# A change to a kernel

A Trainium2 kernel in Tile for eight cores. Each change is traced through the code before it is run; then its result is given, and at the end why.

## The reference

~~~python
import numpy as np
import jax
import jax.numpy as jnp
def _softmax(x, axis=-1):
    return jax.nn.softmax(x, axis=axis)
def _gelu(x):
    return jax.nn.gelu(x, approximate=True)
def _silu(x):
    return jax.nn.silu(x)
def _sigmoid(x):
    return jax.nn.sigmoid(x)
def _layernorm(x, axis=-1, eps=1e-05):
    m = jnp.mean(x, axis=axis, keepdims=True)
    v = jnp.var(x, axis=axis, keepdims=True)
    return (x - m) / jnp.sqrt(v + eps)
def _scatter_add(tgt, idx, src, axis=0):
    return tgt.at[idx].add(src)
def _segment_sum(src, seg, n):
    return jax.ops.segment_sum(src, seg, n)
kernel_name = 'mk_cond_resid_d2_seqx_r2_10ffca'
def setup_float32(seed: int=0):
    np.random.seed(seed)
    _w = jnp.asarray
    def _rec_inputs():
        import jax
        import jax.numpy as jnp
        _rk = jax.random.key(0)
        x = -7.109e-05 + 0.9999 * jax.random.normal(jax.random.fold_in(_rk, 1), (8, 1024, 512), jnp.float32)
        _lenS = 1024 - jax.random.randint(jax.random.fold_in(_rk, 7), (8,), 0, max(1, 1024 // 4) + 1, jnp.int32)
        _lenS2 = 1024 - jax.random.randint(jax.random.fold_in(_rk, 8), (8,), 0, max(1, 1024 // 4) + 1, jnp.int32)
        cond_1024 = -0.00356592 + 0.997978 * jax.random.normal(jax.random.fold_in(_rk, 11), (8, 512), jnp.float32)
        return (x, cond_1024)
    x, cond_1024 = _rec_inputs()
    def _L0_cond_setup():
        import jax, jax.numpy as jnp
        import numpy as np
        import math
        N, T, D, H = (128, 256, 512, 512)
        key = jax.random.key(0)
        k1, k2, k3, k4 = jax.random.split(key, 4)
        x = jax.random.normal(k1, (N, T, D), dtype=jnp.float32)
        h0 = jax.random.normal(k2, (N, H), dtype=jnp.float32)
        Wx = jax.random.normal(k3, (D, H), dtype=jnp.float32) / math.sqrt(D)
        Wh = jax.random.normal(k4, (H, H), dtype=jnp.float32) / math.sqrt(H)
        b = jnp.zeros((H,), dtype=jnp.float32)
        return {'x': x, 'h0': h0, 'Wx': Wx, 'Wh': Wh, 'b': b}
    _L0_cond_all = _L0_cond_setup()
    _L0_cond_in = {k: v for k, v in _L0_cond_all.items() if k in ('Wx', 'Wh', 'b')}
    del _L0_cond_all
    def _L1_cond_setup():
        import jax, jax.numpy as jnp
        import numpy as np
        N, T, D, H = (128, 256, 512, 512)
        key = jax.random.key(0)
        k1, k2, k3, k4 = jax.random.split(key, 4)
        x = jax.random.normal(k1, (N, T, D), dtype=jnp.float32)
        h0 = jax.random.normal(k2, (N, H), dtype=jnp.float32)
        Wx = jax.random.normal(k3, (D, H), dtype=jnp.float32) / np.sqrt(D)
        Wh = jax.random.normal(k4, (H, H), dtype=jnp.float32) / np.sqrt(H)
        b = jnp.zeros((H,), dtype=jnp.float32)
        return {'x': x, 'h0': h0, 'Wx': Wx, 'Wh': Wh, 'b': b}
    _L1_cond_all = _L1_cond_setup()
    _L1_cond_in = {k: v for k, v in _L1_cond_all.items() if k in ('Wx', 'Wh', 'b')}
    del _L1_cond_all
    return {'x': x, 'cond_1024': cond_1024, 'L0_cond_Wx': _L0_cond_in['Wx'], 'L0_cond_Wh': _L0_cond_in['Wh'], 'L0_cond_b': _L0_cond_in['b'], 'L1_cond_Wx': _L1_cond_in['Wx'], 'L1_cond_Wh': _L1_cond_in['Wh'], 'L1_cond_b': _L1_cond_in['b']}
def reference_float32(x, cond_1024, L0_cond_Wx, L0_cond_Wh, L0_cond_b, L1_cond_Wx, L1_cond_Wh, L1_cond_b):
    import jax
    import jax.numpy as jnp
    def _L0_cond_ref(x, h0, Wx, Wh, b):
        import jax, jax.numpy as jnp
        import numpy as np
        import math
        N, T, D, H = (128, 256, 512, 512)
        xW = jnp.einsum('ntd,dh->nth', x, Wx) + b
        def step(h_prev, xw_t):
            h_next = jnp.tanh(h_prev @ Wh + xw_t)
            return (h_next, h_next)
        _, hs = jax.lax.scan(step, h0, jnp.swapaxes(xW, 0, 1))
        return jnp.swapaxes(hs, 0, 1)
    def _L1_cond_ref(x, h0, Wx, Wh, b):
        import jax, jax.numpy as jnp
        import numpy as np
        N, T, D, H = (128, 256, 512, 512)
        xW = jnp.einsum('ntd,dh->tnh', x, Wx) + b
        def step(h, xw_t):
            h_next = jnp.tanh(h @ Wh + xw_t)
            return (h_next, h_next)
        _, hs = jax.lax.scan(step, h0, xW)
        return jnp.swapaxes(hs, 0, 1)
    x = x + _L0_cond_ref(x, cond_1024, L0_cond_Wx, L0_cond_Wh, L0_cond_b)
    x = x + _L1_cond_ref(x, cond_1024, L1_cond_Wx, L1_cond_Wh, L1_cond_b)
    return x
_drawn_inputs = setup_float32
def setup_float32(seed=0):
    import zlib
    import numpy as np
    out = dict(_drawn_inputs(seed))
    spreads = {'L0_cond_b': (0.0, 0.1), 'L1_cond_b': (0.0, 0.1)}
    factors = {}
    for name, (base, spread) in spreads.items():
        noise = np.random.default_rng([zlib.crc32(name.encode()), seed]).standard_normal(out[name].shape)
        drawn = base * np.exp(spread * noise) if base else spread * noise
        out[name] = jnp.asarray(drawn.astype(out[name].dtype))
    for name, factor in factors.items():
        out[name] = (out[name] * factor).astype(out[name].dtype)
    return out
def setup_inputs():
    return {k: jnp.asarray(v).astype(jnp.bfloat16) for k, v in setup_float32(0).items()}
def reference(**inputs):
    out = reference_float32(**{k: v.astype(jnp.float32) for k, v in inputs.items()})
    return jax.tree.map(lambda v: v.astype(jnp.bfloat16), out)
~~~

## The kernel

This version passes the check below.

~~~python
import concourse.bass as bass
import concourse.tile as tile
from concourse import mybir
from concourse.libnrt import PhysicalAddress, get_dma_mask_from_physical, logical_to_physical_core_id
from concourse.masks import make_identity
BF = mybir.dt.bfloat16
F32 = mybir.dt.float32
AF = mybir.ActivationFunctionType
ALU = mybir.AluOpType
ET = mybir.EngineType
T = 1024
D = 512
K = 4
L = 22
C = (T + L - 1) // L
NP = L // 2
CL = T - (C - 1) * L
WARM = (14, 13)
WARMUPS = 6
MO = 66
TOL = D * 2.0 ** -16
W2 = WARM[1]
ORDER = list(range(W2, L)) + list(range(W2))
def input_shard_spec():
    return {
        "x": (("core_a", "core_b", "hbm"), None, None),
        "cond_1024": (("core_a", "core_b", "hbm"), None),
    }
def cols(j):
    return C if j < CL else C - 1
def kernel(tc, ins, outs):
    nc = tc.nc
    x = ins["x"][0]
    out = outs[0][:, :, :]
    import contextlib
    st = contextlib.ExitStack()
    with st:
        pool = st.enter_context(tc.sbuf_pool(name="sb", bufs=1))
        wpool = st.enter_context(tc.sbuf_pool(name="warm", bufs=2))
        ps_chain = st.enter_context(tc.psum_pool(name="psc", bufs=1))
        ps_xw = st.enter_context(tc.psum_pool(name="psx", bufs=2))
        ps_tr = st.enter_context(tc.psum_pool(name="pst", bufs=2))
        rows = pool.tile([2 * C, NP, D], BF, name="rows")
        xs = [rows[:, i] for i in range(NP)]
        rows1 = pool.tile([C, NP, D], BF, name="rows1")
        own = [(rows[0:C] if j % 2 == 0 else rows1[:])[:, j // 2] for j in range(L)]
        wx = [pool.tile([128, K, D], BF, name=f"wx{l}") for l in range(2)]
        wht = pool.tile([128, 2, K, D], BF, name="wh")
        wh = [wht[:, l] for l in range(2)]
        bT = [pool.tile([128, K], BF, name=f"b{l}") for l in range(2)]
        h0T = pool.tile([128, K], BF, name="h0T")
        def load_x(engs, i, m=1):
            n = cols(2 * i)
            for jj in range(2):
                src = bass.AP(x.tensor, x.offset + (2 * i + jj) * D, [[L * D, n], [2 * D, m], [1, D]])
                engs[jj].dma_start(out=rows[jj * C:jj * C + n, i:i + m], in_=src)
        def load_w(eng, t, name, ks=range(K)):
            src = ins[name].rearrange("(k p) h -> p k h", p=128)
            ks = list(ks)
            eng.dma_start(out=t[:, ks[0]:ks[-1] + 1], in_=src[:, ks[0]:ks[-1] + 1])
        seq = [L - WARM[0] + s for s in range(WARM[0])] + list(range(L - WARM[0]))
        pairs = []
        for j in seq:
            if j // 2 not in pairs:
                pairs.append(j // 2)
        warmer = pool.tile([128, 512], BF, name="warmer")
        ident = pool.tile([128, 128], BF, name="ident")
        ones = pool.tile([128, 128], BF, name="ones")
        nc.vector.memset(warmer[:], 0.0)
        for i in [p for p in pairs if cols(2 * p) < C]:
            nc.vector.memset(rows[:, i], 0.0)
        nc.vector.memset(ones[:], 1.0)
        make_identity(nc, ident[:])
        with tc.manual_schedule(engines={ET.SP, ET.Activation}):
            load_x([nc.sync, nc.scalar], pairs[0])
            load_w(nc.sync, wx[0], "L0_cond_Wx")
            load_x([nc.sync, nc.scalar], pairs[1])
            load_w(nc.scalar, wh[0], "L0_cond_Wh")
            for i, m in ((6, 1), (7, 1), (8, 3), (0, 4)):
                load_x([nc.sync, nc.sync], i, m)
            with nc.allow_non_contiguous_dma(reason="state and bias columns"):
                nc.sync.dma_start(out=h0T[:], in_=ins["cond_1024"][0].rearrange("(k p) -> p k", p=128))
                nc.sync.dma_start(out=bT[1][:], in_=ins["L1_cond_b"].rearrange("(k p) -> p k", p=128))
            load_w(nc.sync, wx[1], "L1_cond_Wx")
            load_w(nc.sync, wh[1], "L1_cond_Wh")
        with nc.allow_non_contiguous_dma(reason="bias columns"):
            nc.gpsimd.dma_start(out=bT[0][:], in_=ins["L0_cond_b"].rearrange("(k p) -> p k", p=128))
        xTt = pool.tile([128, NP, K, 2, C], BF, name="xT")
        xT = [xTt[:, i] for i in range(NP)]
        x2f = pool.tile([128, NP * K * 2 * C + MO], BF, name="x2T")
        nc.gpsimd.memset(x2f[:, NP * K * 2 * C:], 0.0)
        x2Tt = x2f[:, 0:NP * K * 2 * C].rearrange("p (i k j c) -> p i k j c", i=NP, k=K, j=2)
        x2T = [x2Tt[:, i] for i in range(NP)]
        xwt = pool.tile([128, 2, L, K, C], F32, name="xw")
        xw = [[xwt[:, l, j] for j in range(L)] for l in range(2)]
        hTt = pool.tile([128, 2, NP, K, 2, C], BF, name="hT")
        hT = [[hTt[:, l, i] for i in range(NP)] for l in range(2)]
        wend = [pool.tile([128, K, C - l], BF, name=f"wend{l}") for l in range(2)]
        okl = pool.tile([128, 2], F32, name="okl")
        ok_mine = pool.tile([128, 1], F32, name="ok_mine")
        ok_all = pool.tile([128, 8, 1], F32, name="ok_all")
        ok_i = pool.tile([128, 1], mybir.dt.int32, name="ok_i")
        big = pool.tile([2 * C, 7, NP, D], BF, name="big")
        chain = [[ps_chain.tile([128, K, 128], F32, name=f"ch{l}{q}")[:, :, 0:C] for q in range(2)] for l in range(2)]
        def busy(n):
            for _ in range(n):
                pw = ps_xw.tile([128, 512], F32, name="pw", tag="pxw")
                nc.tensor.matmul(pw[:], lhsT=warmer[:, :128], rhs=warmer[:], start=True, stop=True)
        pts = {}
        def transposes(i, half):
            if half == 0:
                pts[i] = ps_tr.tile([128, K, 2 * C], BF, name="ptr", tag="pt")
            pt = pts[i]
            for m in (2 * half, 2 * half + 1):
                nc.tensor.transpose(pt[:, m, :], xs[i][:, m * 128:(m + 1) * 128], ident[0:2 * C, 0:2 * C])
            if half == 1:
                nc.vector.tensor_copy(xT[i].rearrange("p k j c -> p k (j c)"), pt[:])
        def xw_unit(l, j, direct=None):
            src = (xT if l == 0 else x2T)[j // 2]
            p = ps_xw.tile([128, K, 128], F32, name="pxw", tag="pxw")
            for m in range(K):
                for k in range(K):
                    nc.tensor.matmul(p[:, m, 0:C], lhsT=wx[l][:, k, m * 128:(m + 1) * 128],
                                     rhs=src[:, k, j % 2], start=(k == 0), stop=(k == K - 1))
            if direct is not None:
                nc.vector.tensor_tensor(out=chain[l][direct % 2][:, :, 1:C], in0=p[:, :, 0:C - 1],
                                        in1=bT[l][:].unsqueeze(2).to_broadcast([128, K, C - 1]), op=ALU.add)
            nc.vector.tensor_tensor(out=xw[l][j], in0=p[:, :, 0:C],
                                    in1=bT[l][:].unsqueeze(2).to_broadcast([128, K, C]), op=ALU.add)
        def add_out(j):
            i, jj = j // 2, j % 2
            n = C - 1 if j >= W2 else C
            nc.vector.tensor_tensor(out=x2T[i][:, :, jj, 0:n], in0=x2T[i][:, :, jj, 0:n], in1=hT[1][i][:, :, jj, 0:n],
                                    op=ALU.add)
        def out_rows_unit(j):
            p = ps_tr.tile([128, D], BF, name="pout", tag="pt")
            for m in range(K):
                o = ((j // 2 * K + m) * 2 + j % 2) * C
                nc.tensor.transpose(p[0:MO, m * 128:(m + 1) * 128], x2f[:, o:o + MO], ident[:])
            return p[0:C]
        state = {}
        def place(l, s):
            if l == 0:
                return (L - WARM[0] + s, 0, C - 1) if s < WARM[0] else (s - WARM[0], 0, C)
            return (s, 0, C - 1) if s < L else (s - L, 1, C)
        def seed(l, s):
            j, a, b = place(l, s)
            lo = 1 if l == 0 and s < WARM[0] else 0
            nc.vector.tensor_copy(chain[l][s % 2][:, :, lo:lo + b - a], xw[l][j][:, :, a:b])
        def step(l, s):
            W = WARM[l]
            j, a, b = place(l, s)
            lo = 1 if l == 0 and s < W else 0
            hi = lo + b - a
            bank = chain[l][s % 2]
            if l == 0 and s < W - 1:
                dst = wpool.tile([128, K, C], BF, name="hw", tag="hw")[:, :, lo:hi]
            elif s == W - 1:
                dst = wend[l][:, :, lo:hi]
            else:
                dst = hT[l][j // 2][:, :, j % 2, a:b]
            if l == 0 and s == 0:
                nc.scalar.activation(dst, xw[0][j][:, :, a:b], AF.Tanh)
            else:
                if l == 1 and s == 0:
                    prev, n = h0T[:].unsqueeze(2), 1
                else:
                    prev, n = state[l], hi - lo
                for m in range(K):
                    for k in range(K):
                        nc.tensor.matmul(bank[:, m, lo:lo + n], lhsT=wh[l][:, k, m * 128:(m + 1) * 128],
                                         rhs=prev[:, k], start=False, stop=(k == K - 1), skip_group_check=True)
                nc.scalar.activation(dst, bank[:, :, lo:hi], AF.Tanh)
            if l == 0 and s == W - 1:
                dst = wend[0][:, :, 0:C]
            state[l] = dst
        dchk = [pool.tile([128, K, C - 1 - l], F32, name=f"d{l}") for l in range(2)]
        dsq = [pool.tile([128, K, C - 1 - l], BF, name=f"dd{l}") for l in range(2)]
        def check_diff(l):
            end = hT[0][NP - 1][:, :, 1, 0:C - 1] if l == 0 else hT[1][(W2 - 1) // 2][:, :, (W2 - 1) % 2, 1:C - 1]
            nc.vector.tensor_tensor(out=dchk[l][:], in0=end, in1=wend[l][:, :, 1:C - l], op=ALU.subtract)
        def check_square(l):
            nc.vector.tensor_tensor(out=dsq[l][:], in0=dchk[l][:], in1=dchk[l][:], op=ALU.mult)
        def check_sum(l):
            n = C - 1 - l
            p = ps_tr.tile([128, n], F32, name="pchk", tag="pt")
            for k in range(K):
                nc.tensor.matmul(p[:], lhsT=ones[:], rhs=dsq[l][:, k], start=(k == 0), stop=(k == K - 1))
            le = pool.tile([128, n], F32, name=f"le{l}")
            nc.vector.tensor_scalar(le[:], p[:], TOL, None, op0=ALU.is_le)
            nc.vector.tensor_reduce(out=okl[:, l:l + 1], in_=le[:], axis=mybir.AxisListType.X, op=ALU.min)
        def add_x2(j):
            i, jj = j // 2, j % 2
            nc.vector.tensor_tensor(out=x2T[i][:, :, jj], in0=xT[i][:, :, jj], in1=hT[0][i][:, :, jj], op=ALU.add)
        S1, S2 = WARM[0] + L, WARM[1] + L
        with tc.manual_schedule(engines={ET.PE, ET.Activation, ET.DVE}):
            busy(WARMUPS)
            transposes(pairs[0], 0)
            transposes(pairs[0], 1)
            for l in range(2):
                for q in range(2):
                    nc.tensor.matmul(chain[l][q], lhsT=warmer[:, :128], start=True, stop=True, skip_group_check=True,
                                     rhs=warmer[:, :K * C].rearrange("p (a b) -> p a b", a=K))
            busy(1)
            xw_unit(0, seq[0])
            step(0, 0)
            transposes(pairs[1], 0)
            transposes(pairs[1], 1)
            xw_unit(0, seq[1], direct=1)
            xw_unit(0, seq[2], direct=2)
            def outputs(t):
                if t > W2:
                    p = out_rows_unit(ORDER[t - 1 - W2])
                if t >= W2:
                    add_out(ORDER[t - W2])
                if t > W2:
                    nc.vector.tensor_copy(own[ORDER[t - 1 - W2]], p)
            for s in range(1, S1):
                j = s - WARM[0]
                step(0, s)
                if s == 1:
                    transposes(pairs[2], 0)
                    transposes(pairs[2], 1)
                if s + 2 < L:
                    xw_unit(0, seq[s + 2])
                if j >= 1:
                    xw_unit(1, j - 1)
                if j >= 0:
                    add_x2(j)
                if j >= 1:
                    seed(1, j - 1)
                if s + 2 < S1:
                    seed(0, s + 2)
                if s == 2:
                    transposes(pairs[3], 0)
                    transposes(pairs[3], 1)
                elif s > 2 and (s + 5) // 2 < NP:
                    transposes(pairs[(s + 5) // 2], 1 - s % 2)
                if s == 4:
                    nc.gpsimd.tensor_copy(wend[0][:, :, 0:1], h0T[:].unsqueeze(2))
                if j >= 2:
                    step(1, j - 2)
                    if j - 2 == W2:
                        nc.vector.tensor_copy(hT[1][(W2 - 1) // 2][:, :, (W2 - 1) % 2, 0:1], wend[1][:, :, 0:1])
                    outputs(j - 2)
            xw_unit(1, L - 1)
            for t in range(L - 2, S2):
                step(1, t)
                outputs(t)
                if t == L - 2:
                    seed(1, t + 1)
                if t + 2 < S2:
                    seed(1, t + 2)
                if t == L + 2:
                    check_diff(0)
                elif t == L + 3:
                    check_square(0)
                elif t == L + 4:
                    check_sum(0)
            p = out_rows_unit(ORDER[-1])
            nc.vector.tensor_copy(own[ORDER[-1]], p)
            check_diff(1)
            check_square(1)
            check_sum(1)
            nc.vector.tensor_tensor(out=ok_mine[:], in0=okl[:, 0:1], in1=okl[:, 1:2], op=ALU.min)
        def out_rows(j, r):
            return bass.AP(out.tensor, out.offset + (r[0] * T + j) * D, [[L * D, cols(j)], [T * D, len(r)], [1, D]])
        def out_own(i, m, jj):
            return bass.AP(out.tensor, out.offset + (2 * i + jj) * D, [[L * D, cols(2 * i)], [2 * D, m], [1, D]])
        with tc.collective(replica_groups=[list(range(8))], shared_outs=[big[:], ok_all[:]], sems=L + 1) as cc:
            for arm in tc.SwitchCoreId([ET.Pool, ET.SP], n=512):
                rank = arm.logical % 8
                if rank == 0:
                    cc.wait_entry_barrier(synchronizes=[big[:]])
                    inc = 0
                    for r in range(1, 8):
                        src = logical_to_physical_core_id(arm.logical + r, arm.node_id_4)
                        mask = get_dma_mask_from_physical(src, arm.pa.phys)
                        inc += bin(mask).count("1")
                    def send_own(i0, m, jj):
                        n = cols(2 * i0 + jj)
                        nc.sync.dma_start(out=out_own(i0, m, jj), in_=(rows1 if jj else rows)[0:n, i0:i0 + m])
                    groups = {3: (0, 2), 7: (2, 2), 11: (4, 2)}
                    for j in ORDER:
                        if j >= W2 - 1:
                            send_own(j // 2, 1, j % 2)
                        p0 = (j % 2) * C
                        src = big[p0:p0 + C, :, j // 2, :]
                        cc.wait_inc(cc.sems[j], inc, acquire=[src])
                        nc.sync.dma_start(out=out_rows(j, range(1, 8)), in_=src[0:cols(j)])
                        if j in groups:
                            for jj in range(2):
                                send_own(*groups[j], jj)
                else:
                    dst = logical_to_physical_core_id(arm.logical - rank, arm.node_id_4)
                    pa = PhysicalAddress.from_phys(dst, arm.node_id_4)
                    mask = get_dma_mask_from_physical(arm.pa.phys, dst)
                    for j in ORDER:
                        p0 = (j % 2) * C
                        cc.remote_dma(big[p0:p0 + C, rank - 1, j // 2, :], own[j], remote_sem=cc.sems[j], pid=pa.pnc,
                                      routing_id=pa.rid, dma_engine_mask=mask)
            inc = cc.remote_dma_broadcast_einops(ok_all[:], ok_mine[:], remote_sem=cc.sems[L], repeat="R p f -> S p R f")
            cc.wait_inc(cc.sems[L], inc, acquire=[ok_all[:]])
        okm = pool.tile([128, 1], F32, name="okm")
        nc.vector.tensor_reduce(out=okm[:], in_=ok_all[:, :, 0], axis=mybir.AxisListType.X, op=ALU.min)
        nc.vector.tensor_copy(ok_i[:], okm[:])
        ok = nc.values_load(ok_i[0:1, 0:1], min_val=0, max_val=1,
                            skip_runtime_bounds_check_because="an integer made from 0.0 or 1.0")
        with tc.If(ok == 0):
            hb = [pool.tile([128, K], BF, name=f"hb{n}") for n in range(2)]
            pre = pool.tile([128, K], F32, name="pre")
            seqx = pool.tile([128, K], F32, name="seqx")
            nc.vector.tensor_copy(x2Tt, xTt[:])
            with tc.For_i(0, 2, 1) as l:
                nc.vector.tensor_copy(hb[0][:], h0T[:])
                with tc.For_i(0, C, 1) as c:
                    with tc.For_i(0, NP, 1) as i:
                        for jj in range(2):
                            p = ps_tr.tile([128, K], F32, name="pseq", tag="pt")
                            for m in range(K):
                                for k in range(K):
                                    nc.tensor.matmul(p[:, m:m + 1], lhsT=wht[:, bass.ds(l, 1), k, m * 128:(m + 1) * 128].squeeze(1),
                                                     rhs=hb[jj][:, k:k + 1], start=(k == 0), stop=(k == K - 1))
                            nc.vector.tensor_copy(
                                seqx[:].unsqueeze(1),
                                xwt[:, bass.ds(l, 1), bass.ds(2 * i + jj, 1), :, bass.ds(c, 1)].squeeze(4).squeeze(1))
                            nc.vector.tensor_tensor(out=pre[:], in0=p[:], in1=seqx[:], op=ALU.add)
                            nc.scalar.activation(hb[1 - jj][:], pre[:], AF.Tanh)
                            nc.vector.tensor_copy(hTt[:, bass.ds(l, 1), bass.ds(i, 1), :, jj, bass.ds(c, 1)].squeeze(4).squeeze(1),
                                                  hb[1 - jj][:].unsqueeze(1))
                nc.vector.tensor_tensor(out=x2Tt, in0=x2Tt, in1=hTt[:, bass.ds(l, 1)].squeeze(1), op=ALU.add)
                with tc.For_i(0, NP, 1) as i:
                    p = ps_xw.tile([128, K, 128], F32, name="pxwf", tag="pxw")
                    for m in range(K):
                        for k in range(K):
                            nc.tensor.matmul(p[:, m, 0:2 * C], lhsT=wx[1][:, k, m * 128:(m + 1) * 128],
                                             rhs=x2Tt[:, bass.ds(i, 1), k].rearrange("p i j c -> p (i j c)"),
                                             start=(k == 0), stop=(k == K - 1))
                    nc.vector.tensor_tensor(
                        out=xwt[:, 1, bass.ds(2 * i, 2)].rearrange("p j k c -> p k j c"),
                        in0=p[:, :, 0:2 * C].rearrange("p k (j c) -> p k j c", j=2),
                        in1=bT[1][:].unsqueeze(2).unsqueeze(3).to_broadcast([128, K, 2, C]), op=ALU.add)
            with tc.For_i(0, NP, 1) as i:
                p = ps_tr.tile([128, D], BF, name="poutf", tag="pt")[0:2 * C]
                for m in range(K):
                    nc.tensor.transpose(p[:, m * 128:(m + 1) * 128],
                                        x2Tt[:, bass.ds(i, 1), m].rearrange("p i j c -> p (i j c)"), ident[:])
                nc.vector.tensor_copy(rows[:, bass.ds(i, 1)].squeeze(1), p)
            for i0, n in ((0, 4), (4, 4), (8, 3)):
                fb = big[:].rearrange("p r i d -> p (r i d)")[:, 0:8 * n * D].rearrange("p (r f) -> p r f", r=8)
                mine = rows[:, i0:i0 + n].rearrange("p i d -> p (i d)")
                with tc.collective(replica_groups=[list(range(8))], shared_outs=[fb], sems=1) as cf:
                    inc = cf.remote_dma_broadcast_einops(fb, mine, remote_sem=cf.sems[0], repeat="R p f -> S p R f")
                    cf.wait_inc(cf.sems[0], inc, acquire=[fb])
                for j in range(2 * i0, 2 * (i0 + n)):
                    p0 = (j % 2) * C
                    src = fb[p0:p0 + cols(j), :, (j // 2 - i0) * D:(j // 2 - i0 + 1) * D]
                    nc.gpsimd.dma_start(out=out_rows(j, range(8)), in_=src)
~~~

## The check

Each version is built for the chip and then run in the instruction-level simulator with its race detector on. The run must end, and the outputs must be finite and agree with the reference within bounds. A version can fail by a data race, a semaphore race, a deadlock, NaN or inf, wrong values, a read of memory that it has not written, or a refusal by the build. The simulator fills memory that was never written with NaN and refuses most reads of bytes that still belong to an earlier tile. Tile gives a tile its slot at its first write; tiles of one tag take their slots in the order in which the code first writes them, while other ready work may be reordered; a deadlock over slots is found when the kernel is built.

## Change 1, to the kernel above

~~~diff
--- before.py
+++ after.py
@@ -17,10 +17,10 @@
 CL = T - (C - 1) * L
 WARM = (14, 13)
 WARMUPS = 6
-MO = 66
 TOL = D * 2.0 ** -16
 W2 = WARM[1]
 ORDER = list(range(W2, L)) + list(range(W2))
+GROUPS = [(W2,)] + [(j, j + 1) for j in list(range(W2 + 1, L, 2)) + list(range(0, W2 - 1, 2))] + [(W2 - 1,)]
 def input_shard_spec():
     return {
         "x": (("core_a", "core_b", "hbm"), None, None),
@@ -42,8 +42,6 @@
         ps_tr = st.enter_context(tc.psum_pool(name="pst", bufs=2))
         rows = pool.tile([2 * C, NP, D], BF, name="rows")
         xs = [rows[:, i] for i in range(NP)]
-        rows1 = pool.tile([C, NP, D], BF, name="rows1")
-        own = [(rows[0:C] if j % 2 == 0 else rows1[:])[:, j // 2] for j in range(L)]
         wx = [pool.tile([128, K, D], BF, name=f"wx{l}") for l in range(2)]
         wht = pool.tile([128, 2, K, D], BF, name="wh")
         wh = [wht[:, l] for l in range(2)]
@@ -87,9 +85,7 @@
             nc.gpsimd.dma_start(out=bT[0][:], in_=ins["L0_cond_b"].rearrange("(k p) -> p k", p=128))
         xTt = pool.tile([128, NP, K, 2, C], BF, name="xT")
         xT = [xTt[:, i] for i in range(NP)]
-        x2f = pool.tile([128, NP * K * 2 * C + MO], BF, name="x2T")
-        nc.gpsimd.memset(x2f[:, NP * K * 2 * C:], 0.0)
-        x2Tt = x2f[:, 0:NP * K * 2 * C].rearrange("p (i k j c) -> p i k j c", i=NP, k=K, j=2)
+        x2Tt = pool.tile([128, NP, K, 2, C], BF, name="x2T")
         x2T = [x2Tt[:, i] for i in range(NP)]
         xwt = pool.tile([128, 2, L, K, C], F32, name="xw")
         xw = [[xwt[:, l, j] for j in range(L)] for l in range(2)]
@@ -127,17 +123,20 @@
                                         in1=bT[l][:].unsqueeze(2).to_broadcast([128, K, C - 1]), op=ALU.add)
             nc.vector.tensor_tensor(out=xw[l][j], in0=p[:, :, 0:C],
                                     in1=bT[l][:].unsqueeze(2).to_broadcast([128, K, C]), op=ALU.add)
-        def add_out(j):
-            i, jj = j // 2, j % 2
-            n = C - 1 if j >= W2 else C
+        def add_out(g):
+            i, jj = g[0] // 2, slice(g[0] % 2, g[-1] % 2 + 1)
+            n = C - 1 if g[0] >= W2 else C
             nc.vector.tensor_tensor(out=x2T[i][:, :, jj, 0:n], in0=x2T[i][:, :, jj, 0:n], in1=hT[1][i][:, :, jj, 0:n],
                                     op=ALU.add)
-        def out_rows_unit(j):
-            p = ps_tr.tile([128, D], BF, name="pout", tag="pt")
+        def out_rows_unit(g):
+            p = ps_tr.tile([2 * C, D], BF, name="pout", tag="pt")
             for m in range(K):
-                o = ((j // 2 * K + m) * 2 + j % 2) * C
-                nc.tensor.transpose(p[0:MO, m * 128:(m + 1) * 128], x2f[:, o:o + MO], ident[:])
-            return p[0:C]
+                nc.tensor.transpose(p[:, m * 128:(m + 1) * 128], x2T[g[0] // 2][:, m].rearrange("p j c -> p (j c)"),
+                                    ident[:])
+            return p
+        def save_rows(g, p):
+            n = C if g[-1] % 2 == 0 else 2 * C
+            nc.vector.tensor_copy(rows[0:n, g[0] // 2], p[0:n])
         state = {}
         def place(l, s):
             if l == 0:
@@ -208,21 +207,27 @@
             transposes(pairs[1], 1)
             xw_unit(0, seq[1], direct=1)
             xw_unit(0, seq[2], direct=2)
+            ends = {g[-1]: g for g in GROUPS}
             def outputs(t):
-                if t > W2:
-                    p = out_rows_unit(ORDER[t - 1 - W2])
-                if t >= W2:
-                    add_out(ORDER[t - W2])
-                if t > W2:
-                    nc.vector.tensor_copy(own[ORDER[t - 1 - W2]], p)
+                g, h = (ends.get(ORDER[u - W2]) if u >= W2 else None for u in (t - 1, t))
+                if g:
+                    p = out_rows_unit(g)
+                if h:
+                    add_out(h)
+                if g:
+                    save_rows(g, p)
+            units = iter(seq[3:])
+            halves = iter([(p, h) for p in pairs[4:] for h in range(2)])
             for s in range(1, S1):
                 j = s - WARM[0]
                 step(0, s)
                 if s == 1:
                     transposes(pairs[2], 0)
                     transposes(pairs[2], 1)
-                if s + 2 < L:
-                    xw_unit(0, seq[s + 2])
+                for _ in range(2 if 10 <= s <= 13 else 1):
+                    u = next(units, None)
+                    if u is not None:
+                        xw_unit(0, u)
                 if j >= 1:
                     xw_unit(1, j - 1)
                 if j >= 0:
@@ -234,31 +239,35 @@
                 if s == 2:
                     transposes(pairs[3], 0)
                     transposes(pairs[3], 1)
-                elif s > 2 and (s + 5) // 2 < NP:
-                    transposes(pairs[(s + 5) // 2], 1 - s % 2)
+                elif s > 2:
+                    for _ in range(2 if s in (5, 7, 9) else 1):
+                        ph = next(halves, None)
+                        if ph is not None:
+                            transposes(*ph)
                 if s == 4:
                     nc.gpsimd.tensor_copy(wend[0][:, :, 0:1], h0T[:].unsqueeze(2))
                 if j >= 2:
                     step(1, j - 2)
                     if j - 2 == W2:
                         nc.vector.tensor_copy(hT[1][(W2 - 1) // 2][:, :, (W2 - 1) % 2, 0:1], wend[1][:, :, 0:1])
-                    outputs(j - 2)
+                    if s < S1 - 1:
+                        outputs(j - 2)
             xw_unit(1, L - 1)
+            seed(1, L - 1)
+            seed(1, L)
+            outputs(L - 3)
             for t in range(L - 2, S2):
                 step(1, t)
+                if L < t + 2 < S2:
+                    seed(1, t + 2)
                 outputs(t)
-                if t == L - 2:
-                    seed(1, t + 1)
-                if t + 2 < S2:
-                    seed(1, t + 2)
-                if t == L + 2:
+                if t == L + 3:
                     check_diff(0)
-                elif t == L + 3:
+                elif t == L + 5:
                     check_square(0)
-                elif t == L + 4:
+                elif t == L + 7:
                     check_sum(0)
-            p = out_rows_unit(ORDER[-1])
-            nc.vector.tensor_copy(own[ORDER[-1]], p)
+            save_rows(GROUPS[-1], out_rows_unit(GROUPS[-1]))
             check_diff(1)
             check_square(1)
             check_sum(1)
@@ -267,7 +276,7 @@
             return bass.AP(out.tensor, out.offset + (r[0] * T + j) * D, [[L * D, cols(j)], [T * D, len(r)], [1, D]])
         def out_own(i, m, jj):
             return bass.AP(out.tensor, out.offset + (2 * i + jj) * D, [[L * D, cols(2 * i)], [2 * D, m], [1, D]])
-        with tc.collective(replica_groups=[list(range(8))], shared_outs=[big[:], ok_all[:]], sems=L + 1) as cc:
+        with tc.collective(replica_groups=[list(range(8))], shared_outs=[big[:], ok_all[:]], sems=len(GROUPS) + 1) as cc:
             for arm in tc.SwitchCoreId([ET.Pool, ET.SP], n=512):
                 rank = arm.logical % 8
                 if rank == 0:
@@ -279,28 +288,31 @@
                         inc += bin(mask).count("1")
                     def send_own(i0, m, jj):
                         n = cols(2 * i0 + jj)
-                        nc.sync.dma_start(out=out_own(i0, m, jj), in_=(rows1 if jj else rows)[0:n, i0:i0 + m])
-                    groups = {3: (0, 2), 7: (2, 2), 11: (4, 2)}
-                    for j in ORDER:
-                        if j >= W2 - 1:
-                            send_own(j // 2, 1, j % 2)
-                        p0 = (j % 2) * C
-                        src = big[p0:p0 + C, :, j // 2, :]
-                        cc.wait_inc(cc.sems[j], inc, acquire=[src])
-                        nc.sync.dma_start(out=out_rows(j, range(1, 8)), in_=src[0:cols(j)])
-                        if j in groups:
+                        nc.sync.dma_start(out=out_own(i0, m, jj), in_=rows[jj * C:jj * C + n, i0:i0 + m])
+                    later = {1: (0, 2), 3: (2, 2), 5: (4, 2)}
+                    for g, sem in zip(GROUPS, cc.sems):
+                        i = g[0] // 2
+                        if i > 5:
+                            for j in g:
+                                send_own(i, 1, j % 2)
+                        src = big[g[0] % 2 * C:(g[-1] % 2 + 1) * C, :, i, :]
+                        cc.wait_inc(sem, inc, acquire=[src])
+                        for j in g:
+                            p0 = j % 2 * C
+                            nc.sync.dma_start(out=out_rows(j, range(1, 8)), in_=big[p0:p0 + cols(j), :, i, :])
+                        if i in later:
                             for jj in range(2):
-                                send_own(*groups[j], jj)
+                                send_own(*later[i], jj)
                 else:
                     dst = logical_to_physical_core_id(arm.logical - rank, arm.node_id_4)
                     pa = PhysicalAddress.from_phys(dst, arm.node_id_4)
                     mask = get_dma_mask_from_physical(arm.pa.phys, dst)
-                    for j in ORDER:
-                        p0 = (j % 2) * C
-                        cc.remote_dma(big[p0:p0 + C, rank - 1, j // 2, :], own[j], remote_sem=cc.sems[j], pid=pa.pnc,
+                    for g, sem in zip(GROUPS, cc.sems):
+                        a, b, i = g[0] % 2 * C, (g[-1] % 2 + 1) * C, g[0] // 2
+                        cc.remote_dma(big[a:b, rank - 1, i, :], rows[a:b, i], remote_sem=sem, pid=pa.pnc,
                                       routing_id=pa.rid, dma_engine_mask=mask)
-            inc = cc.remote_dma_broadcast_einops(ok_all[:], ok_mine[:], remote_sem=cc.sems[L], repeat="R p f -> S p R f")
-            cc.wait_inc(cc.sems[L], inc, acquire=[ok_all[:]])
+            inc = cc.remote_dma_broadcast_einops(ok_all[:], ok_mine[:], remote_sem=cc.sems[-1], repeat="R p f -> S p R f")
+            cc.wait_inc(cc.sems[-1], inc, acquire=[ok_all[:]])
         okm = pool.tile([128, 1], F32, name="okm")
         nc.vector.tensor_reduce(out=okm[:], in_=ok_all[:, :, 0], axis=mybir.AxisListType.X, op=ALU.min)
         nc.vector.tensor_copy(ok_i[:], okm[:])
~~~

### Trace

1. The diff, in order.
 - Constants: `MO` goes, `GROUPS` arrives. With L=22, C=47 and W2=13 it is (13,), (14,15), (16,17), (18,19), (20,21), (0,1) … (10,11), (12,): 12 groups.
 - `rows1` and `own` go. `x2f` with its tail becomes a plain tile `x2Tt`.
 - `add_out`, `out_rows_unit` and the new `save_rows` work per group (tag "pt", `rows`).
 - `outputs(t)` uses `ends`. Iterators `units` and `halves` reschedule `xw_unit(0, …)` and `transposes`.
 - The last trip's `outputs` moves past the loop. Layer-1 seeds 21 and 22 move ahead of the tail loop (banks `chain[1][0]` and `chain[1][1]`).
 - The checks move to t = 25, 27 and 29.
 - The collective has 13 semaphores, with sends and waits per group out of `rows` and into `big`.

2. `units`: `seq` is 8..21, 0..7 and `pairs` is 4..10, 0..3. Does each unit find its `xT`?
 - s=1 takes 11 (pair 5, before the loop). s=2 takes 12 (pair 6, transposed at s=1). s=4 takes 14 (pair 7, at s=2).
 - Halves: s=3 and s=4 do pair 8; s=5 both halves of pair 9; s=6 and s=7 pair 10, with pair 0 half 0 also at s=7; s=8 pair 0 half 1; s=9 pair 1; s=10 and s=11 pair 2; s=12 and s=13 pair 3.
 - s=6 takes 16 (pair 8), s=8 takes 18 (pair 9), s=10 takes 20 and 21 (pair 10), s=11 takes 0 and 1, s=12 takes 2 and 3, s=13 takes 4 and 5, s=14 takes 6 (pair 3, finished at s=13), s=15 takes 7.
 Every pair is finished on an earlier trip, so no unwritten `xT` is read.

3. `seed(0, s + 2)` needs `xw[0][seq[s+2]]`. One unit per trip starting at `seq[3]` gives exactly `seq[s+2]`, and the doubled trips only run ahead. At s=20 the seed reaches step 22, whose j=8 was made before the loop.

4. `out_rows_unit`: `x2T[i][:, m]` flattened is [128, 94] contiguous; the output is [94, 128] bf16 in a 1024-byte row, within one 2 KiB bank. Is the padded column 46 of j ≥ 12 written? `add_x2` writes all 47 columns from `xT` (the rows were cleared by `memset(rows[:, i], 0.0)`) and from `hT[0]`, whose second pass covers 0..C. It is written and finite.

5. `save_rows`: (13,) copies `rows[0:94, 6]`, with j=12's half still unfinished. Is that half sent early? The peer sends `rows[a:b, i]` with a=47, b=94, and rank 0 sends `rows[jj * C:…]` with jj=1. Group (12,) rewrites only `rows[0:47, 6]`, disjoint from the first send, and is sent after that. All engine accesses here start at partition 0.

6. `outputs(t)`: t=14 gives g=(13,), h=None. t=15 adds (14,15) and t=16 transposes it. t=34 adds (12,), and the closing `save_rows(GROUPS[-1], …)` emits it. `add_out` selects `slice(1,2)` for (13,), `slice(0,2)` for pairs and `slice(0,1)` for (12,), with n=46 for j ≥ 13. Could `add_out` alter `x2T` before `xw_unit(1, …)` reads it? The latest unit is `xw_unit(1, L - 1)` after the loop; (20,21) is added at t=21, and (18,19) by `outputs(L - 3)`, also after it. The order holds.

7. Semaphores: `zip(GROUPS, cc.sems)` pairs 12 groups with semaphores 0..11, and `cc.sems[-1]` is the thirteenth, for `ok_all`. Sender and receiver use the same zip. `inc` still sums one mask count per peer, and each peer still sends once per semaphore. The inside of `remote_dma` is not printed. `later` fires at i=1, 3, 5 and sends pairs 0–5, already saved by then.

8. The layer-1 seeds. A step uses `bank = chain[l][s % 2]`, so steps 20 and 22 share `chain[1][0]`, and steps 19 and 21 share `chain[1][1]`.
 - First trips: at s=15 (j=1), `seed(1, 0)` fills bank 0. At s=16, `seed(1, 1)` fills bank 1, then `step(1, 0)` consumes bank 0. The seed is one step ahead.
 - Last trip, s=35 (j=21): `seed(1, 20)` fills bank 0, then `step(1, 19)` consumes bank 1.
 - After the loop: `seed(1, L - 1)` is seed 21 into bank 1, free since step 19. Then `seed(1, L)` is seed 22 into bank 0.
 Has bank 0's seed 20 been consumed? Step 20 is first issued by `for t in range(L - 2, S2): step(1, t)`, later in the code. Previously both seeds followed `step(1, 20)`. So `seed(1, L)` overwrites columns 0..45 of bank 0 with `xw[1][0][:, :, 1:47]` before step 20 reads `xw[1][20]` there.

9. Consequence. Step 20 accumulates `Wh·h19` on chunk 0's projection and writes tanh of that as `hT[1][10][:, :, 0]`, a finite wrong state. Then `if L < t + 2 < S2` at t=20 tests 22 < 22, which is false, so bank 0 is not seeded again. Step 22's matmuls have `start=False`; by the Trainium skill's PSUM page they add where the written bit is set, and the bits were set by the opening `start=True` matmuls over K*C columns. Step 22 therefore holds xw + Wh·h19 + Wh·h21, an extra term of order one. At t=21 `seed(1, 23)` follows step 21, so later seeds are right, but the error decays only through the recurrence.

10. Is this a race instead? The seed is a DVE write and the step is PE accumulation then an ACT read, all in program order, and Tile tracks same-bank accesses. The order is definite, only wrong.

11. Could the guarded fallback repair it? `ok == 0` recomputes everything. `check_diff(1)` compares step 34 with `wend[1]`, the warm-up state of step 12. The fault in step 22 is an extra `Wh·h` term, seen 12 steps later; the warm-up's own omission is a missing `Wh·h` at step 0, also seen 12 steps later at step 12. Both are of like size and decay alike. With pre-activation variance near 2, tanh's squared slope averages about a third, so 12 steps leave roughly 1e-6 per element against TOL's 2^-16, about 1.5e-5. The check would probably accept, since it looks only at j=12 after the error has faded. `check_diff(0)` does not touch layer 1. The fallback is the only way to a pass, and it is unlikely.

12. Weighing. The regrouping, the iterators and the semaphores close. The certain fault is `seed(1, L)` overwriting bank 0 before step 20, on every schedule and every core: output rows of j=20 and 21, and those of j=0 and the next few, should be finite and wrong by order one. The forecast is wrong values, with a small chance that the fallback is triggered and rewrites the output.

Verdict before the run: it gives wrong values (chance of passing: 4 in 100).

### Result

The version gave wrong values.

~~~text
AssertionError: relative error 1.497642e-01 > 2e-2
assert 0.1497642118507463 < 0.02
~~~

## Trying a fix

Step 8 found the fault: `seed(1, L)` fills bank `chain[1][0]` before step 20. The relative error 0.1498 against 0.02 is the finite wrong output that step 9 derives from steps 20 and 22. Seed 22 must follow `step(1, 20)`; seed 21 may stay early.

~~~diff
--- before.py
+++ after.py
@@ -255,9 +255,8 @@
             xw_unit(1, L - 1)
             seed(1, L - 1)
-            seed(1, L)
             outputs(L - 3)
             for t in range(L - 2, S2):
                 step(1, t)
-                if L < t + 2 < S2:
+                if t + 2 < S2:
                     seed(1, t + 2)
                 outputs(t)
~~~

At t=20 the loop now issues `step(1, 20)`, then seed 22 into bank 0; at t=21 it issues seed 23 into bank 1, and so on to seed 34. Seed 21 is issued once, after step 19 and `xw_unit(1, L - 1)`. No tile, bank or semaphore count changes. The remaining risk is a second fault in the regrouped rows or sends, which the trace found to close. Chance of passing: 93 in 100.

The patched version passed the check.

The run confirms that issuing seed 22 after `step(1, 20)` and widening the guard to `t + 2 < S2` is enough for the check; the patched version was not run on a chip. The patch cures the fault: each bank is again seeded once, between its two steps. It gives up only the early issue of seed 22; seed 21 stays early. The removal of the early seed and the wider guard were tested together only.

## Why change 1 failed

The rule comes from the code: `bank = chain[l][s % 2]`, so in either layer a seed for step s+2 must follow step s. The first kernel kept to it by issuing both seeds at `t == L - 2`, after `step(1, t)`.

The same overwrite would be expected on a chip, because the order is fixed by the program; no chip run is shown.

The trace in hindsight. The forecast of wrong values was right, and so was its cause. Steps 8 and 9 decided it. Recounted, the schedule in step 2 (pair 10 finished at s=7, unit 20 at s=10), the 12 groups and 13 semaphores, and columns 0..45 all hold. "Chunk 0" in step 9 is a loose name: `xw[1][0]` holds position j=0 of every column.

Step 11 says that `ok == 0` recomputes everything, which is too wide: the fallback recomputes both recurrences and layer 1's projections, but it reuses `xT` and layer 0's `xw`. It also names only the extra `Wh·h19` in step 22, although h21 is wrong there too, because it follows the wrong h20. The step rests on an estimate of the squared difference, about 1e-6 against 2^-16 per element. The wrong output is consistent with the fallback not having rewritten it, but the value of `ok` is not shown. Step 7 left the inside of `remote_dma` aside as unprinted. The patched version keeps the regrouped transposes, iterators and semaphores and passes, which supports the closings in steps 2 to 7.

To carry over. When a seed or preload for a two-bank accumulator is moved at a loop boundary, list per bank the order seed, consume, next seed for the last trips. Test the guard at the boundary index, so that no bank is refilled before its step or left unseeded.
